# A change to a kernel

A Trainium2 kernel in raw Bass. Each change is traced through the code before it is run; then its result is given, and at the end why.

## The inputs

From the reference program:

~~~python
kernel_name = 'mk_adj_resnorm_d4_adj_64_10cda7'
~~~

The reference program's inputs, by name, type and shape:

~~~text
x: float32 [4096, 64]
adj: float32 [4096, 4096]
L0_gnn_weight: float32 [4, 64, 64]
L1_gnn_W_gat: float32 [64, 64]
L1_gnn_a_gat: float32 [128, 1]
L1_gnn_w_ih_e: float32 [192, 128]
L1_gnn_w_hh_e: float32 [192, 64]
L1_gnn_b_ih_e: float32 [192]
L1_gnn_b_hh_e: float32 [192]
L1_gnn_w_ih_n: float32 [192, 64]
L1_gnn_w_hh_n: float32 [192, 64]
L1_gnn_b_ih_n: float32 [192]
L1_gnn_b_hh_n: float32 [192]
L2_gnn_weight: float32 [64, 64]
L2_gnn_bias: float32 [64]
L3_gnn_weight: float32 [64, 64]
L3_gnn_bias: float32 [64]
~~~

## The kernel

This version passes the check below. Parts that the changes do not touch are left out, as marked.

~~~python
from contextlib import ExitStack
import numpy as np
import concourse.bass as bass
from concourse import mybir
ALU = mybir.AluOpType
ACT = mybir.ActivationFunctionType
AX_X = mybir.AxisListType.X
F32 = mybir.dt.float32
BF16 = mybir.dt.bfloat16
I16 = mybir.dt.int16
U8 = mybir.dt.uint8
P = 128
N = 4096
F = 64
NB = N // P
QC = 1024
NQ = N // QC
GB = 4
NS = NB // GB
HALF = 512
CB = QC // P
# ... lines 22 to 33 left out
DIST_SCALE = 2.0 ** -2
# ... lines 35 to 37 left out
FAR = 2.0 ** 40
def adjacency_stack(nc, adjT, x, xT, cheb_w, gatWT, gat_a2, wieT, wheT, bie, bhe, winT, whnT, bin_, bhn,
                    w2, b2, w3, b3, out):
    adj_slots = adjT.rearrange("(g k p) (q c) -> p g k q c", k=GB, p=P, c=QC)
    codes_dram = nc.dram_tensor("codes", [SLOTS, 2, P, GB * HALF], U8, kind="Internal").ap()
    ctx = ExitStack()
    with ctx:
# ... lines 45 to 48 left out
        ps = ctx.enter_context(nc.psum_tensor("ps", [P, 8, HALF], F32))
        WORK = 26 * 1024
        ring = sb("ring", [P, RING, GB, QC])
        X = sb("X", [P, NB, F])
# ... lines 53 to 55 left out
        turn_in = sb("turn_in", [P, QC])
# ... lines 57 to 59 left out
        stats = sb("stats", [P, 10, NB])
# ... lines 61 to 99 left out
        sets = [carve(2 * GB * QC // 2) for _ in range(2)]
# ... lines 101 to 105 left out
        row_sum = carve(NQ * QC).rearrange("p (q c) -> p q c", c=QC)
        count_in = carve(QC)
        spare = work[:, WORK - 2 * GB * QC:WORK].rearrange("p (r k c) -> p r k c", r=2, k=GB)
        assert at[0] <= WORK - 2 * GB * QC
        more_words = carve(2 * 2 * QC // 2, 0)
        less_words = carve(2 * 2 * QC // 2)
        negs_words = carve(2 * 2 * QC)
# ... lines 113 to 117 left out
        weighted_in = carve(QC)
        hT = carve(QC)[0:F + 1, :]
# ... lines 120 to 126 left out
        decay_rooms = [work[:, WORK - 2 * QC:WORK], ring[:, 1, 0:2, :].rearrange("p k c -> p (k c)"), more_words, less_words]
# ... lines 128 to 131 left out
        MOVE = 96
        U_COLS = 128
        KD = F + 5
        ROWS = 96
        fold_hi = carve(4 * HALF, 0).rearrange("p (i c) -> p i c", c=HALF)
        aggT = carve(N // 2)
        angles = carve(3 * QC).rearrange("p (u c) -> p u c", u=3)
        fold_odd = carve(8 * HALF).rearrange("p (i c) -> p i c", c=HALF)
        assert at[0] == 11 * QC
# ... lines 141 to 143 left out
        UT = dist_region[0:ROWS, :]
        signs_w = dist_region[MOVE:MOVE + 3, 0:N // 2].bitcast(BF16)
        signs_m = dist_region[MOVE:MOVE + 3, N // 2:N].bitcast(BF16)
        VT = carve(N)[0:ROWS, :]
        logs = [stage_words[:], carve(QC), turn_in[:]]
# ... lines 149 to 153 left out
        sums2_in = [turn_in[:]] * 3 + [x_moved_words[:, 0:QC]]
# ... lines 155 to 161 left out
        def own_blocks(slot, s):
            first = slot[:, 0, s * GB * P:(s * GB + 1) * P]
            return bass.AP(first.tensor, first.offset, [first.ap[0], (QC + P, GB), (1, P)])
        UNITS = NQ * (NQ + 1) // 2 * CB
        TURN_OF = (0, 1, 4, 5, 2, 3, 6, 7)
        class Unit:
            def __init__(self, n, J, I, k):
                self.n, self.J, self.I, self.k = n, J, I, k if J == I else TURN_OF[k]
                k = self.k
                self.off = J != I
                self.rows = J * CB + k
                self.log = logs[n % 3]
                self.angle = angles[:, n % 3, :]
                self.banks = 2 * (n % 2)
        off_left = [(J, I, k) for I in range(NQ) for J in range(I) for k in range(CB)]
        own_left = [(I, I, k) for I in range(NQ) for k in range(CB)]
        units, off_units, own_units = [], [], []
        for five in range(UNITS // 5):
            for kind in "OODOD" if five < UNITS // 5 - 1 else "OOODD":
                left, stream = (off_left, off_units) if kind == "O" else (own_left, own_units)
                u = Unit(len(units), *left.pop(0))
                u.place = len(stream)
                stream.append(u)
                units.append(u)
        for stream in (off_units, own_units):
            for u, before, after in zip(stream, [None] + stream, stream[1:] + [None]):
                u.first = not before or before.I != u.I
                u.last = not after or after.I != u.I
        ends = [u for u in units if u.last]
        for stream in (off_units, own_units):
            done = 0
            for u in stream:
                u.kept_before = done
                if u.last:
                    done = ends.index(u) + 1
        for u in units:
            u.sums = 4 if u.off else 5
            u.edges = ring[:, 0, u.place % 4, :] if u.off else ring[:, 1, u.place % 2, :]
        for u in off_units:
            u.offs = u.place
            u.quad = u.place // GB
            u.cols = slice(u.place % GB * P, (u.place % GB + 1) * P)
# ... lines 204 to 212 stand in the diff
        products_end = []
        n = 0
        for quad, end in enumerate(quad_ends):
            n = max(n, end + 3, LAST_AT + 4)
            left = list(range(CB))
            while left:
                turns = sum(units[i].off for i in (n - 1, n - 2) if i < UNITS)
                room = len(left) if end == quad_ends[-1] else 3 if quad < 2 else 2 if turns == 2 else 1
                products[n] += [(quad, c) for c in left[:room]]
                left = left[room:]
                n += 1
            products_end.append(n - 1)
        def unit_at(n):
            return units[n] if 0 <= n < UNITS else None
        def off_at(n):
            u = unit_at(n)
            return u if u and u.off else None
        PAIRS = 2 * NS
        L2_TILES = [(Q, s) for part in ((0, 1, 2, 3), (4, 5), (6, 7)) for Q in (0, 1) for s in part]
        L2_TILES += [(Q, s) for Q in (2, 3) for s in range(NS)]
        def ends_at(Q):
            return L2_TILES.index((Q, NS - 1))
        SUM_AT, READ_AT, SPREAD_AT = (15, 17, 25), (17, 19, 27), (18, 20, 28)
        TURN_AT, OUT_AT = (22, 23, 30), (24, 25)
        FOLD_BANKS = (0, 2, 4, 7)
        GROUPS = ((0, 1), (2,), (3,))
        ROOT_AT, SCALE_AT = (21, 29), (22, 30)
        ACT_ONLY = 12
        def wait_for_room(eng, i):
# ... lines 242 to 323 left out
        bias_added = sem("bias_added")
        ext_steps = sem("ext_steps")
        ext_ready = sem("ext_ready")
        uv_ready = sem("uv_ready")
        ut_copied = sem("ut_copied")
        vt_copied = sem("vt_copied")
        vt_tail_copied = sem("vt_tail_copied")
        signs_copied = sem("signs_copied")
# ... lines 332 to 342 left out
        weighted = sem("weighted")
# ... lines 344 to 374 left out
        class Tile:
            def __init__(self, t):
# ... lines 377 to 386 left out
                self.banks = 4 * (self.turn % 2)
# ... lines 388 to 394 left out
        for a in tiles:
# ... lines 396 to 405 left out
            else:
                a.slot = held.index(want)
# ... lines 408 to 419 left out
        def _(sp):
# ... lines 421 to 452 left out
            for i, (Q, s) in enumerate(L2_TILES):
# ... lines 454 to 456 left out
                src = codes_dram[Q * NS + s:Q * NS + s + 1].rearrange("a h p n -> p (a h) n")
                sp.dma_start(code_in[:, r].rearrange("p h k c -> p h (k c)"), src).then_inc(code_loaded[r], 16)
            def load_off(u):
                r = u.place // 2 % 2
                b = u.J * CB + u.k
                src = adj_slots[:, b // GB:b // GB + 1, b % GB:b % GB + 2, u.I:u.I + 1, :].rearrange(
                    "p a k b c -> p (a k) (b c)")
                sp.dma_start(ring[:, 0, 2 * r:2 * r + 2], src).then_inc(edges_in[0][r], 16)
            def load_own(u):
                src = adj_slots[:, u.rows // GB:u.rows // GB + 1, u.rows % GB, u.I:u.I + 1, :].rearrange(
                    "p a b c -> p (a b c)")
                sp.dma_start(u.edges, src).then_inc(edges_in[1][u.place % 2], 16)
            def load_strip(quad):
                J, I = units[quad_ends[quad]].J, units[quad_ends[quad]].I
                for t in range(2):
                    first = t * HALF + quad % 2 * 2 * P
                    src = adj_slots[:, I * 2:(I + 1) * 2, :, J:J + 1, first:first + 2 * P].rearrange(
# ... lines 474 to 481 left out
            for u in own_units[0:2]:
# ... lines 483 to 485 left out
            turns = [(own_units[i - 2].n + 1, 0, i) for i in range(2, len(own_units))]
            turns += [(off_units[i - 3].n + 1, 1, i) for i in range(4, len(off_units), 2)]
            turns += [(quad_ends[q - 2] + 1, 2, q) for q in range(2, len(quad_ends))]
            for done, kind, i in sorted(turns):
                if kind == 0:
                    sp.wait_ge(gathered, done)
                    load_own(own_units[i])
# ... lines 493 to 499 left out
        def _(pool):
# ... lines 501 to 506 left out
                step(nc.gpsimd.affine_select(out=ap, in_=ap, compare_op=ALU.not_equal, fill=fill, base=base,
                                             pattern=[[-1, width]], channel_multiplier=1))
            step(nc.gpsimd.memset(ident[:], 0.0))
            diagonal(ident[:], 0, 1.0, P)
            step(nc.gpsimd.memset(offdiag[:], 1.0))
            diagonal(offdiag[:], 0, 0.0, P)
            step(nc.gpsimd.memset(offdiag_b[:], 1.0))
            diagonal(offdiag_b[:], 0, 0.0, P)
            step(nc.gpsimd.memset(fold[:], 0.0))
            diagonal(fold[:], 0, 1.0, F)
            diagonal(fold[:], -F, 1.0, F)
            step(nc.gpsimd.memset(minus_ones[:], -1.0))
            step(nc.gpsimd.memset(ones[:], 1.0))
            step(nc.gpsimd.memset(ones_f[:], 1.0))
            step(nc.gpsimd.memset(pick[:], 0.0))
            for i in range(4):
                step(nc.gpsimd.memset(pick[i * 32:i * 32 + 1, 0:1], 0.5))
                step(nc.gpsimd.memset(pick[i * 32:i * 32 + 1, 1:2], -0.5))
            step(nc.gpsimd.memset(w3_pick[:], -1.0 / F))
            for h in range(2):
                diagonal(w3_pick[:, h * F:(h + 1) * F], -1, 1.0 - 1.0 / F, F)
                step(nc.gpsimd.memset(w3_pick[:, (h + 1) * F - 1:(h + 1) * F], 0.0))
            step(nc.gpsimd.memset(code_bias[:], MAX_NEIGH - CODE_BIAS))
            step(nc.gpsimd.memset(later_or_self[:], -1.0))
            step(nc.gpsimd.affine_select(out=later_or_self[:], in_=later_or_self[:], compare_op=ALU.is_gt, fill=0.0,
                                         base=0, pattern=[[-1, P]], channel_multiplier=1))
            diagonal(later_or_self[:], 0, CODE_BIAS, P)
            pool.sem_inc(consts_made, 1)
            for i in range(SLOTS):
                pool.wait_ge(code_loaded[i % RING], (i // RING + 1) * 16)
# ... lines 537 to 542 stand in the diff
                nc.gpsimd.tensor_scalar(signs_w[:, cols], UT[F:F + 3, cols], -FAR / DIST_SCALE, None,
                                        ALU.mult).then_inc(last_signs_copied, 1)
                pool.wait_ge(vt_tail_copied, 4 + h)
                pool.wait_ge(last_signs_copied, 2 * h + 1)
                nc.gpsimd.tensor_copy(signs_m[:, cols], VT[F:F + 3, cols]).then_inc(last_signs_copied, 1)
                pool.wait_ge(last_signs_copied, 2 * h + 2)
            for u in units:
                pool.wait_ge(g_made, u.n + 1)
                if u.off:
                    pool.wait_ge(edges_in[0][u.place // 2 % 2], (u.place // 4 + 1) * 16)
# ... lines 553 to 558 stand in the diff
        @block.tensor
        def _(pe):
            def first(n):
                if n == 0:
                    pe.wait_ge(weights_made, 1)
                if n >= 2:
                    pe.wait_ge(first_read, n - 1)
                pe.wait_ge(xT_in[n // 2], 16)
                for c in range(8):
                    b = n * 8 + c
                    part = xT_parts[n // 2][:, b % (NB // 2) * P:(b % (NB // 2) + 1) * P]
                    mm = nc.tensor.matmul(ps[:, 4 + n % 2, c * F:(c + 1) * F], part, w_first[:], start=True, stop=True)
                mm.then_inc(first_ready, 1)
            def att_weights():
                pe.wait_ge(first_read, 4)
                nc.tensor.matmul(ps[:, 4, 0:2], gatWT_sb[:], gat_a_sb[:], start=True, stop=True)
                nc.tensor.matmul(ps[:, 4, F:2 * F], w3_pick[:], w3_sb[:], start=True, stop=True)
                nc.tensor.matmul(ps[:, 5, 0:3 * F], gatWT_sb[:], winT_sb[:], start=True, stop=True).then_inc(
                    gat_ready, 1)
            def rank(a):
                u = a.ranked % 2
                for j in range(GB):
                    k = GB - 1 - j
                    bank = (2, 3, 6, 7)[k]
                    pe.wait_ge(later_made, a.ranked * GB + j + 1)
                    if j % 2 == 0 and a.ranked:
                        pe.wait_ge(codes_made, 2 * a.ranked - 1 + j // 2)
                    nc.tensor.matmul(ps[:, bank, :], later_or_self[:], mask[:, u, k, :], start=True, stop=False)
                    mm = nc.tensor.matmul(ps[:, bank, :], minus_ones[:], later[:, u, j, :], start=False, stop=True)
                    if j % 2:
# ... lines 589 to 603 left out
            def turn(n):
                last = tiles[n * NS]
                pe.wait_ge(product_copied, 2 * (n + 1))
                for c in range(CB):
                    mm = nc.tensor.matmul(ps[:, last.banks + c // 4, (c % 4) * P:(c % 4 + 1) * P],
                                          turn_in[:, c * P:(c + 1) * P], turn_w[:, last.p, :], start=True, stop=True)
                mm.then_inc(turned, 1)
                if last.p == 1:
# ... lines 612 to 622 left out
            for a in tiles:
# ... lines 624 to 633 left out
                for pair in range(2):
                    for h in range(2):
                        start, stop = a.s == 0 and pair == 0, a.s == NS - 1 and pair == 1
                        cols = slice(h * HALF, (h + 1) * HALF)
                        for i in range(2):
                            k = 2 * pair + i
                            mm = nc.tensor.matmul(ps[i * F:(i + 1) * F, a.banks + h, :], rows_of(a, k),
                                                  a.room[:, k, cols], start=start, stop=stop)
# ... lines 642 to 694 left out
            def hidden(n, blocks):
                pe.wait_ge(sums_weighted, n + 1)
                pe.wait_ge(scores_read, n + 1)
                for c in blocks:
                    bank, cols = 5 + c % 3, slice(c * P, (c + 1) * P)
                    if c >= 3:
                        pe.wait_ge(hid_read, n * CB + c - 2)
                    nc.tensor.matmul(ps[:, bank, :], hT[:, cols], w_hid[:].rearrange("p g n -> p (g n)"),
                                     start=True, stop=True)
                    nc.tensor.matmul(ps[:, bank, 0:3 * F], turn_in[:, cols], w_edge[:], start=False, stop=True,
                                     skip_group_check=True)
                    nc.tensor.matmul(ps[:, bank, 4 * F:7 * F], weighted_in[:, cols], w_att[:], start=False, stop=True,
# ... lines 707 to 721 left out
            for q in range(NQ):
                for m in range(PAIRS):
# ... lines 724 to 742 left out
                    for i in range(2):
# ... lines 744 to 747 left out
                        for h in range(2):
                            cols = slice(h * HALF, (h + 1) * HALF)
                            if start and q:
                                pe.wait_ge(sums_copied[h], 2 * q - 1)
                            nc.tensor.matmul(ps[0:F, h, :], rows, ring[:, r, k, cols], start=start, stop=stop)
                            nc.tensor.matmul(ps[F:P, h, :], rows, negs[:, pair, i, cols], start=start, stop=stop)
                            if start and q:
                                pe.wait_ge(sums_copied[h], 2 * q)
                            for t in range(3):
                                part = parts[:, g * GB + k, t * F:(t + 1) * F]
                                nc.tensor.matmul(ps[0:F, 2 + h, :], part, more[:, pair, i, cols],
                                                 start=start and t == 0, stop=stop and t == 2)
                                mm = nc.tensor.matmul(ps[F:P, 2 + h, :], part, less[:, pair, i, cols],
                                                      start=start and t == 0, stop=stop and t == 2)
                    mm.then_inc(pair_used, 1)
            def decayed(i):
                Q, s = L2_TILES[i]
# ... lines 765 to 769 left out
                if s == 0 and Q < 2:
                    for copied in sums_copied:
                        pe.wait_ge(copied, 2 * NQ)
                if s == 0 and Q == 2:
                    pe.wait_ge(hid_read, NB)
                    pe.wait_ge(support_read, NQ)
                for k in range(GB):
                    for h in range(2):
                        w = decay[i % DECAYS][:, k, h * HALF:(h + 1) * HALF].bitcast(BF16)
                        nc.tensor.matmul(ps[:, 2 * Q + h, :], parts2[:, s * GB + k, 0:2 * F], w,
                                         start=s == 0 and k == 0, stop=False)
                for k in (0, 2):
                    for h in range(2):
                        for t in range(2):
                            w = decay[i % DECAYS][:, k + t, h * HALF:(h + 1) * HALF].bitcast(BF16)
                            mm = nc.tensor.matmul(ps[t * F:(t + 1) * F, 2 * Q + h, :],
# ... lines 786 to 788 left out
            def fold_sums(Q):
                pe.wait_ge(sum2_copied, 2 * (Q + 1))
                for c in range(CB):
                    mm = nc.tensor.matmul(ps[:, FOLD_BANKS[Q], c * F:(c + 1) * F], sums2_in[Q][:, c * P:(c + 1) * P],
# ... lines 793 to 795 left out
            def turn_nodes(n):
# ... lines 797 to 800 left out
                mm.then_inc(uv_ready, 1)
            def wait_for_copies(n):
                pe.wait_ge(ut_copied, n)
                pe.wait_ge(vt_copied, n)
                pe.wait_ge(vt_tail_copied, n)
            def turn_last_nodes(h):
# ... lines 807 to 813 left out
                mm.then_inc(uv_ready, 1)
# ... lines 815 to 830 left out
            def distances(u):
                if u.first:
                    wait_for_copies(COPIED[u.I])
                if u.n >= 2:
                    pe.wait_ge(sum_made, u.n - 1)
                for h in range(2):
                    cols = slice(u.I * QC + h * HALF, u.I * QC + (h + 1) * HALF)
                    mm = nc.tensor.matmul(ps[:, u.banks + h, :], UT[:, u.rows * P:(u.rows + 1) * P], VT[:, cols],
                                          start=True, stop=True)
                mm.then_inc(dist_ready, 1)
            def push_apart(u):
                if u.first:
                    pe.wait_ge(signs_copied, 2 * min(u.I + 1, 3))
                if u.first and u.I == 3:
                    pe.wait_ge(last_signs_copied, 4)
                pe.wait_ge(prod_made, u.n + 1)
                for h in range(2):
                    cols = slice(u.I * QC + h * HALF, u.I * QC + (h + 1) * HALF)
                    mm = nc.tensor.matmul(ps[:, u.banks + h, :], signs_w[:, u.rows * P:(u.rows + 1) * P],
                                          signs_m[:, cols], start=False, stop=True, skip_group_check=True)
                mm.then_inc(far_added, 1)
            def move_x(n):
                bank = 5 if n else 7
                if n:
                    pe.wait_ge(direct_added, [u.n for u in ends].index(MOVED_AT[n] - 3) + 1)
                else:
                    pe.wait_ge(sum2_read, NQ)
                if n >= 2:
                    wait_for_copies(COPIED[n])
                for c in range(CB):
                    b = n * CB + c
                    mm = nc.tensor.matmul(ps[:, bank, c * F:(c + 1) * F], UT[0:F, b * P:(b + 1) * P], w3_sb[:],
                                          start=True, stop=True)
                mm.then_inc(moved_made, 1)
            def turn_g(u, h):
                if h == 0:
                    pe.wait_ge(g_made, u.n + 1)
                if u.offs or h:
                    pe.wait_ge(mirror_weighted, 2 * u.offs + h)
                else:
                    pe.wait_ge(sum2_copied, 2 * NQ)
                for c in range(GB):
                    mm = nc.tensor.transpose(ps[:, 6, c * P:(c + 1) * P],
                                             u.angle[:, (h * GB + c) * P:(h * GB + c + 1) * P], ident[:])
                mm.then_inc(g_turned, 1)
            def gather(u):
                pe.wait_ge(weighted, u.n + 1)
# ... lines 878 to 884 stand in the diff
                    pe.wait_ge(moved_kept, u.I + 1)
                for h in range(2):
                    mm = nc.tensor.matmul(ps[h * F:(h + 1) * F, u.sums, :], points[:, u.rows, :],
                                          u.edges[:, h * HALF:(h + 1) * HALF], start=u.first, stop=u.last)
                mm.then_inc(gathered, 1)
            def mirror_products(quad, c):
                u = units[quad_ends[quad]]
                if c == 0:
                    pe.wait_ge(points_made, 2 * (u.I + 1))
                    pe.wait_ge(mirror_weighted, 2 * GB * (quad + 1))
                    if quad:
                        pe.wait_ge(mirror_added, quad)
                    else:
                        wait_for_copies(COPIED[3])
                for t in range(2):
                    mm = nc.tensor.matmul(ps[t * F:(t + 1) * F, 7, 0:2 * P], points[:, u.I * CB + c, :],
                                          folded[quad % 2][c // 4][:, c % 4, t * 2 * P:(t + 1) * 2 * P],
                                          start=c == 0, stop=c == CB - 1)
                if c == CB - 1:
                    mm.then_inc(mirrored, 1)
            for i in range(12, SLOTS - 1):
                decayed(i)
                if i in SUM_AT:
                    fold_sums(SUM_AT.index(i))
                if i in TURN_AT:
                    turn_nodes(TURN_AT.index(i))
                if i == SLOTS - 3:
                    distances(units[0])
            for n in range(LAST_PERIOD):
                if unit_at(n):
# ... lines 915 to 925 left out
                if n in MOVED_AT:
                    move_x(MOVED_AT.index(n))
# ... lines 928 to 936 left out
            for n in range(NQ):
                for j in range(GB):
                    for h in range(2):
                        cols = slice(n * HALF + j * P, n * HALF + (j + 1) * P)
                        mm = nc.tensor.matmul(ps[:, 2 * n + h, j * P:(j + 1) * P], aggT[h * F:(h + 1) * F, cols],
                                              spread[h * F:(h + 1) * F, :], start=True, stop=True)
                mm.then_inc(agg_turned, 1)
        def copy_product(act, n):
            last = tiles[n * NS]
# ... lines 946 to 948 left out
            nc.scalar.activation(turn_in[:, HALF:QC], ps[:, last.banks + 1, :], ACT.Copy).then_inc(product_copied, 1)
# ... lines 950 to 966 left out
        def _(act):
# ... lines 968 to 1033 left out
            def copy_sums(n):
# ... lines 1035 to 1037 left out
                nc.scalar.activation(weighted_in[:, HALF:QC], ps[:, 1, :], ACT.Copy).then_inc(sums_copied[1], 1)
                nc.scalar.activation(turn_in[:, HALF:QC], ps[:, 3, :], ACT.Copy).then_inc(sums_copied[1], 1)
# ... lines 1040 to 1108 left out
                    if q >= 2 and m == 9:
                        copy_rows(q - 2)
                    if q and m == 10:
                        read_hidden(q - 1, range(4))
                    if q >= 2 and m == 11:
                        read_supports(q - 2)
                        part2(q - 2, 0)
                    if q and m == 11:
                        read_hidden(q - 1, range(4, CB))
                    if q >= 2 and m == 13:
                        part2(q - 2, 1)
                    if q and m == 15:
                        new_state(q - 1)
                    if q >= 2 and m == 15:
                        part2(q - 2, 2)
                    if q == NQ - 1 and m in (12, 14):
                        make_decays((m - 12) // 2)
            def copy_sums2(Q):
                act.wait_ge(decay_used, ends_at(Q) + 1)
                if Q:
                    act.wait_ge(sum2_turned, Q)
                else:
                    act.wait_ge(hid_ready, NB)
                nc.scalar.activation(sums2_in[Q][:, HALF:QC], ps[:, 2 * Q + 1, :], ACT.Copy).then_inc(sum2_copied, 1)
            def root2(g):
                quarters_in = GROUPS[g]
                blocks = slice(quarters_in[0] * CB, (quarters_in[-1] + 1) * CB)
                act.wait_ge(var_made[2], quarters_in[-1] + 1)
                nc.scalar.activation(stats[:, 4, blocks], stats[:, 3, blocks], ACT.Ln).then_inc(root2_made, 1)
                act.wait_ge(root2_made, 2 * g + 1)
# ... lines 1139 to 1150 stand in the diff
            copy_sums(3)
            copy_h(3)
            make_decays(2)
            make_decays(3)
            exps(3)
            make_decays(4)
            make_decays(5)
            root1(2)
            act.preload_act_table_set("exp_and_others")
            copy_rows(2)
            read_hidden(3, range(4))
            read_supports(2)
            part2(2, 0)
            read_hidden(3, range(4, CB))
            make_decays(6)
            part2(2, 1)
            new_state(3)
            make_decays(7)
            part2(2, 2)
            make_decays(8)
            make_decays(9)
            root1(3)
            act.preload_act_table_set("natural_log_exp_and_others")
            make_decays(10)
            copy_rows(3)
            read_supports(3)
            part2(3, 0)
            make_decays(11)
            part2(3, 1)
            make_decays(12)
            part2(3, 2)
            make_decays(13)
            for i in range(14, SLOTS):
                make_decays(i)
                if i in SUM_AT:
# ... lines 1186 to 1195 stand in the diff
                nc.scalar.activation(VT[F:ROWS, cols], ps[MOVE:U_COLS, 7, :], ACT.Copy).then_inc(vt_tail_copied, 1)
            def raise_dist(u):
                act.wait_ge(dist_ready, u.n + 1)
                if u.n >= 3:
                    act.wait_ge(g_made, u.n - 2)
                nc.scalar.activation(u.log, ps[:, u.banks:u.banks + 2, :].rearrange("p h c -> p (h c)"),
                                     ACT.Relu, bias=DIST_SCALE, scale=1.0).then_inc(raised, 1)
            raise_dist(units[0])
            for n in range(LAST_PERIOD):
                v = unit_at(n - 1)
                if v:
                    act.wait_ge(sum_made, v.n + 1)
                    nc.scalar.activation(v.angle, v.angle, ACT.Ln, bias=1.0, scale=2.0 / DIST_SCALE).then_inc(
                        angle_made, 1)
                u = unit_at(n)
                if u:
                    act.wait_ge(prod_made, u.n + 1)
                    nc.scalar.activation(u.log, u.log, ACT.Ln, bias=TINY_PROD, scale=1.0).then_inc(log_made, 1)
                    if u.n >= 3:
                        act.wait_ge(weighted, u.n - 2)
                        w = units[u.n - 3]
                        if w.off:
# ... lines 1218 to 1231 stand in the diff
                    copy_last_nodes((n - LAST_AT) // 2)
            def scale_sums(n):
                act.wait_ge(sums_read, n + 1)
                act.wait_ge(scales_made, 1)
                for c in range(CB):
                    b = n * CB + c
                    ins = nc.scalar.activation(Y[:, b, :], ps[:, 2 * n + c // GB, c % GB * P + F:(c % GB + 1) * P],
                                               ACT.Copy, scale=kc[:, b:b + 1])
                ins.then_inc(sums_scaled, 1)
            def square_move(n):
                act.wait_ge(move_made, n + 1)
                blocks = slice(n * CB, (n + 1) * CB)
                nc.scalar.activation(rooms[1][:, blocks, :], rooms[0][:, blocks, :], ACT.Square).then_inc(
                    move_squared, 1)
            def size_roots(i):
                two = slice(2 * i * CB, 2 * (i + 1) * CB)
                act.wait_ge(size_raised, i + 1)
                nc.scalar.activation(stats[:, 3, two], stats[:, 1, two], ACT.Ln).then_inc(size_act, 1)
                act.wait_ge(size_act, 3 * i + 1)
                nc.scalar.activation(stats[:, 2, two], stats[:, 3, two], ACT.Exp, scale=-0.5).then_inc(size_act, 1)
            def size_decay(i):
                two = slice(2 * i * CB, 2 * (i + 1) * CB)
                act.wait_ge(size_ready, i + 1)
                nc.scalar.activation(stats[:, 3, two], stats[:, 1, two], ACT.Exp, scale=-2.0).then_inc(size_act, 1)
            def square_rows(n):
                act.wait_ge(centred, n + 1)
                blocks = slice(n * CB, (n + 1) * CB)
                nc.scalar.activation(rooms[1][:, blocks, :], Y[:, blocks, :], ACT.Square).then_inc(far_squared, 1)
            def scale_rows(n):
# ... lines 1261 to 1292 left out
        def _(dve):
# ... lines 1294 to 1363 left out
            def copy_product_dve(n):
                last = tiles[n * NS]
# ... lines 1366 to 1368 left out
                V.tensor_copy(turn_in[:, 0:HALF], ps[:, last.banks, :]).then_inc(product_copied, 1)
            def read_turned(n):
                last = tiles[n * NS]
                dve.wait_ge(turned, n + 1)
                turned_rows = ps[:, last.banks:last.banks + 2, :].rearrange("p a (c f) -> p (a c) f", f=2 * F)
                if last.p == 0:
                    V.tensor_copy(T1[:, last.blocks, :], turned_rows[:, :, 0:F])
                if last.p == 1:
                    V.scalar_tensor_tensor(T2[:, last.blocks, :], turned_rows[:, :, 0:F], 2.0, X[:, last.blocks, :],
# ... lines 1378 to 1382 left out
                V.tensor_tensor(Y[:, last.blocks, :], turned_rows[:, :, F:2 * F], Y[:, last.blocks, :],
                                ALU.add).then_inc(turn_read, 1)
                if last.p == 1:
                    dve.wait_ge(counts_turned, n - NQ + 1)
                    V.tensor_copy(degrees[:, last.blocks, :],
                                  ps[:, 2, 0:2 * CB].rearrange("p (c n) -> p c n", n=2)).then_inc(counts_read, 1)
                if last.p == 2:
                    dve.wait_ge(turn_read, n + 1)
                    norm_sums(last.q + 1, T1[:, last.blocks, :])
# ... lines 1392 to 1562 left out
            def centre_rows(l, n):
                step = row_step(l, n, 0)
                blocks = slice(n * CB, (n + 1) * CB)
                dve.wait_ge(layer1_sum if l == 1 else bias_added, n + 1)
                step(V.tensor_reduce(stats[:, 0, blocks], Y[:, blocks, :], AX_X, ALU.add))
                step(V.tensor_scalar(stats[:, 1, blocks], stats[:, 0, blocks], 1.0 / F, None, ALU.mult))
                step(V.tensor_tensor(Y[:, blocks, :], Y[:, blocks, :],
                                     stats[:, 1, blocks].unsqueeze(2).broadcast_to(wide), ALU.subtract))
# ... lines 1571 to 1591 left out
            for q in range(NQ):
                for m in range(PAIRS):
# ... lines 1594 to 1622 left out
                    if q >= 2 and m == 4:
                        centre_rows(1, q - 2)
# ... lines 1625 to 1649 left out
            def copy_sums2(Q):
                dve.wait_ge(decay_used, ends_at(Q) + 1)
                if Q:
                    dve.wait_ge(sum2_turned, Q)
                else:
                    dve.wait_ge(hid_ready, NB)
                V.tensor_copy(sums2_in[Q][:, 0:HALF], ps[:, 2 * Q, :]).then_inc(sum2_copied, 1)
# ... lines 1657 to 1669 left out
                dve.wait_ge(ext_steps, 1)
                step(V.scalar_tensor_tensor(tmp, inv, -0.5, var, ALU.mult, ALU.mult))
                step(V.tensor_tensor(tmp, tmp, inv, ALU.mult))
                step(V.scalar_tensor_tensor(inv, tmp, 1.5, inv, ALU.add, ALU.mult))
                step(V.tensor_tensor(room2, total, inv, ALU.mult))
                step(V.tensor_tensor(norm2, room2, inv, ALU.mult))
                step(V.tensor_scalar(gap, norm2, -1.0, 1.0, ALU.mult, ALU.add))
                step(V.scalar_tensor_tensor(room2, gap, -1.0, gap, ALU.mult, ALU.max))
                step(V.tensor_scalar(room2, room2, TINY_GAP, None, ALU.max))
                step(V.reciprocal(U[:, blocks, U_A], room2))
            def scale2_words(g):
                step, blocks = scale2_step(g * SCALE2_STEPS + 9), blocks_of(g)
                inv, norm2, gap, row_scale = (stats[:, i, blocks] for i in (5, 6, 7, 9))
                u_a, u_b = U[:, blocks, U_A], U[:, blocks, U_B]
                step(V.tensor_tensor(row_scale, inv, u_a, ALU.mult))
                step(V.tensor_tensor(u_b, norm2, u_a, ALU.mult))
                step(V.tensor_tensor(U[:, blocks, U_E], u_b, u_a, ALU.add))
                step(V.tensor_scalar(U[:, blocks, U_POS], gap, 0.0, None, ALU.is_ge))
                step(V.tensor_scalar(U[:, blocks, U_NEG], gap, 0.0, None, ALU.is_lt))
                step(V.tensor_scalar(U[:, blocks, MOVE + 1], U[:, blocks, U_NEG], 0.5, None, ALU.mult))
                step(V.tensor_scalar(U[:, blocks, MOVE + 2], U[:, blocks, U_POS], 0.5, None, ALU.mult))
                step(V.tensor_scalar(U[:, blocks, MOVE + 3], u_a, -0.5, None, ALU.mult))
                step(V.tensor_scalar(U[:, blocks, MOVE + 4], u_b, -0.5, None, ALU.mult))
            def scale2_rows(g):
                for n in GROUPS[g]:
                    rows = slice(n * CB, (n + 1) * CB)
                    V.tensor_tensor(U[:, rows, 0:F], Y[:, rows, :],
                                    stats[:, 9, rows].unsqueeze(2).broadcast_to(wide), ALU.mult).then_inc(ext_ready, 1)
            def scale2(g):
                scale2_roots(g)
# ... lines 1700 to 1710 stand in the diff
                blocks = slice(Q * CB, (Q + 1) * CB)
                V.tensor_tensor(Y[:, blocks, :], ps[:, FOLD_BANKS[Q], :].rearrange("p (c f) -> p c f", f=F), Y[:, blocks, :],
                                ALU.add).then_inc(sum2_read, 1)
# ... lines 1714 to 1720 stand in the diff
            score_gate(3)
            share_gate(3)
            centre_rows(1, 2)
            row_spread(1, 2)
            weigh_sums(3)
            scale_rows1(2)
            rest2(2, 0)
            reset_gate(3)
            raw_gate(3)
            rest2(2, 1)
            update_gate(3)
            join_gate(3)
            end_gate(3)
            centre_rows(1, 3)
            row_spread(1, 3)
            scale_rows1(3)
            V.memset(U[:, :, F:U_COLS], 0.0).then_inc(ext_steps, 1)
            rest2(3, 0)
            make_decays(12)
            rest2(3, 1)
            make_decays(13)
            for i in range(14, SLOTS):
                make_decays(i)
                if i in SUM_AT:
# ... lines 1745 to 1750 stand in the diff
                    scale2(SCALE_AT.index(i))
                if i in OUT_AT:
                    copy_nodes(OUT_AT.index(i))
            gap = stats[:, 7, :]
            gap = stats[:, 7, :]
            def multiply(u):
                dve.wait_ge(raised, u.n + 1)
                V.scalar_tensor_tensor(u.log, ps[:, u.banks:u.banks + 2, :].rearrange("p h c -> p (h c)"), 0.0, u.log,
                                       ALU.max, ALU.mult).then_inc(prod_made, 1)
            def mirror_weights(u, h):
                dve.wait_ge(g_turned, 2 * u.offs + h + 1)
                if u.place % GB == 0 and h == 0:
                    dve.wait_ge(strip_in[u.quad % 2], (u.quad // 2 + 1) * 32)
                    if u.quad >= 2:
                        dve.wait_ge(mirrored, u.quad - 1)
                V.tensor_tensor(folded[u.quad % 2][h][:, :, u.cols], ps[:, 6, :].rearrange("p (b c) -> p b c", c=P),
                                strip(u.quad)[:, h * GB:(h + 1) * GB, u.cols], ALU.mult).then_inc(mirror_weighted, 1)
            sums_added = [0, 0]
            summed = set()
            def wait_for_sums():
                for added, times in zip((direct_added, mirror_added), sums_added):
                    if times:
                        dve.wait_ge(added, times)
            def add_sums(part, width, bank):
                sums = aggT[:, part * 2 * P:part * 2 * P + width]
                parts_in = {part, part + width // (2 * P) - 1}
                if parts_in & summed:
                    assert parts_in <= summed
                    return V.tensor_tensor(sums, sums, bank, ALU.add)
                summed.update(parts_in)
                return V.tensor_copy(sums, bank)
            def add_direct(u):
                dve.wait_ge(gathered, u.n + 1)
                wait_for_sums()
                add_sums(2 * u.I, HALF, ps[:, u.sums, :]).then_inc(direct_added, 1)
# ... lines 1786 to 1801 left out
                V.tensor_copy(kc[:, blocks], U[:, blocks, U_A]).then_inc(scale_steps, 1)
            def make_scales():
                step = steps_on(scale_steps, NQ)
                dve.wait_ge(scale_steps, NQ)
                step(V.tensor_scalar(kx, edge_sum[:], 1e-8, None, ALU.max))
                step(V.reciprocal(stats[:, 0, :], kx))
                step(V.tensor_scalar(kx, gap, MIN_NORM, -0.5, ALU.max, ALU.mult))
                step(V.tensor_tensor(kx, kx, stats[:, 0, :], ALU.mult))
                step(V.tensor_tensor(kc, kc, kx, ALU.mult))
                step(V.tensor_tensor(kc, kc, gap, ALU.mult))
                V.tensor_scalar(kc, kc, -DIST_SCALE, None, ALU.mult).then_inc(scales_made, 1)
            multiply(units[0])
            make_points(0)
            for n in range(LAST_PERIOD):
                v = unit_at(n - 3)
                if v and v.last:
                    add_direct(v)
                if n - 1 in products_end[:-1]:
                    quad = products_end.index(n - 1)
                    add_mirror(quad, units[quad_ends[quad]])
                v = unit_at(n - 1)
                if v:
                    dve.wait_ge(angle_made, v.n + 1)
                    dve.wait_ge(inv_made, v.n + 1)
                    V.scalar_tensor_tensor(v.angle, v.angle, ANGLE_CLIP, v.log, ALU.min, ALU.mult).then_inc(g_made, 1)
                if off_at(n - 2):
                    mirror_weights(units[n - 2], 0)
                u = unit_at(n)
                if u:
                    dve.wait_ge(root_made, u.n + 1)
# ... lines 1832 to 1848 stand in the diff
                if n == 6:
                    scale2_words(2)
                if n == 7:
                    scale2_rows(2)
                if n - 1 in MOVED_AT:
                    keep_moved(MOVED_AT.index(n - 1))
                if n in (LAST_AT + 1, LAST_AT + 3):
                    copy_last_nodes((n - LAST_AT) // 2)
                if n in POINTS_AT:
                    make_points(POINTS_AT.index(n) + 1)
                if n == SCALES_AT:
                    make_scales()
                if ROWS_AT <= n < ROWS_AT + NQ:
                    norm_rows(2, n - ROWS_AT)
            add_mirror(len(quad_ends) - 1, units[quad_ends[-1]])
            dve.wait_ge(direct_added, len(ends))
            dve.wait_ge(mirror_added, len(quad_ends))
            dve.wait_ge(normed[2], NQ)
            dve.wait_ge(scales_made, 1)
            step = steps_on(tail_steps)
            move, room = rooms
            def move_rows(n):
                blocks = slice(n * CB, (n + 1) * CB)
                sums = ps[:, 2 * n:2 * n + 2, :].rearrange("p h (c f) -> p (h c) f", f=2 * F)[:, :, 0:F]
                dve.wait_ge(agg_turned, n + 1)
                step(V.tensor_tensor(room[:, blocks, 0:F - 1], X[:, blocks, 1:F], sums[:, :, 0:F - 1], ALU.mult))
                step(V.tensor_scalar(room[:, blocks, F - 1:F], sums[:, :, F - 1:F], -0.5, None, ALU.mult))
                dve.sem_inc(sums_read, 1)
                step(V.tensor_reduce(stats[:, 0, blocks], room[:, blocks, :], AX_X, ALU.add))
                step(V.tensor_tensor(stats[:, 0, blocks], stats[:, 0, blocks], kx[:, blocks], ALU.mult))
# ... lines 1879 to 1982 left out
~~~

## The check

Each version is built for the chip and then run in the instruction-level simulator with its race detector on. The run must end, and the outputs must be finite and agree with the reference within bounds. A version can fail by a data race, a semaphore race, a deadlock, NaN or inf, wrong values, a read of memory that it has not written, or a refusal by the build. The simulator fills memory that was never written with NaN and refuses most reads of bytes that still belong to an earlier tile.

## Change 1, to the kernel above

~~~diff
--- before.py
+++ after.py
@@ -204,9 +204,9 @@
         quad_ends = [u.n for u in off_units if u.place % GB == GB - 1]
         LAST_PERIOD = UNITS + 3
         COPIED = (1, 2, 3, 5)
-        MOVED_AT = [3] + [u.n + 3 for u in own_units if u.last and u.I < NQ - 1]
+        MOVED_AT = [6] + [u.n + 3 for u in own_units if u.last and u.I < NQ - 1]
         LAST_AT = 8
-        POINTS_AT = [4, 14, 32]
+        POINTS_AT = [1, 14, 32]
         SCALES_AT = 48
         ROWS_AT = 50
         products = [[] for _ in range(LAST_PERIOD)]
@@ -537,6 +537,15 @@
                 wait_for_room(pool, i)
                 nc.gpsimd.tensor_scalar(decay[i % DECAYS][:, 3, :].rearrange("p (h c) -> p h c", h=2),
                                         code_in[:, i % RING, :, 3, :], 128.0, None, ALU.mult).then_inc(decay_pool, 1)
+            def copy_third_signs():
+                cols = slice(2 * QC, 3 * QC)
+                pool.wait_ge(ut_copied, 3)
+                nc.gpsimd.tensor_scalar(signs_w[:, cols], UT[F:F + 3, cols], -FAR / DIST_SCALE, None,
+                                        ALU.mult).then_inc(signs_copied, 1)
+                pool.wait_ge(vt_tail_copied, 3)
+                pool.wait_ge(signs_copied, 5)
+                nc.gpsimd.tensor_copy(signs_m[:, cols], VT[F:F + 3, cols]).then_inc(signs_copied, 1)
+                pool.wait_ge(signs_copied, 6)
             def copy_last_signs(h):
                 cols = slice(3 * QC + h * HALF, 3 * QC + (h + 1) * HALF)
                 pool.wait_ge(ut_copied, 4 + h)
@@ -553,6 +562,9 @@
                 else:
                     pool.wait_ge(edges_in[1][u.place % 2], (u.place // 2 + 1) * 16)
                 nc.gpsimd.tensor_tensor(u.edges, u.edges, u.angle, ALU.mult).then_inc(weighted, 1)
+                if u.n == 2:
+                    pool.wait_ge(weighted, u.n + 1)
+                    copy_third_signs()
                 if u.n in (LAST_AT + 3, LAST_AT + 5):
                     pool.wait_ge(weighted, u.n + 1)
                     copy_last_signs((u.n - LAST_AT - 3) // 2)
@@ -878,7 +890,6 @@
                 pe.wait_ge(points_made, 2 * (u.J + 1))
                 if u.n == 0:
                     wait_for_copies(3)
-                    pe.wait_ge(signs_copied, 6)
                 if u.first and u.kept_before:
                     pe.wait_ge(direct_added, u.kept_before)
                 if u.first and not u.off and u.I:
@@ -1139,12 +1150,18 @@
                 nc.scalar.activation(stats[:, 5, blocks], stats[:, 4, blocks], ACT.Exp, scale=-0.5).then_inc(
                     root2_made, 1)
             def copy_nodes(n):
-                act.wait_ge(vt_copied, n + 1)
+                act.wait_ge(uv_ready, n + 1)
                 cols = slice(n * QC, (n + 1) * QC)
                 banks = ps[:, 2 * n:2 * n + 2, :].rearrange("p h c -> p (h c)")
                 nc.scalar.activation(UT[:, cols], banks[0:ROWS], ACT.Copy, scale=-2.0 * DIST_SCALE).then_inc(
                     ut_copied, 1)
+            def copy_tails(n):
+                cols = slice(n * QC, (n + 1) * QC)
+                banks = ps[:, 2 * n:2 * n + 2, :].rearrange("p h c -> p (h c)")
                 nc.scalar.activation(VT[F:ROWS, cols], banks[MOVE:U_COLS], ACT.Copy).then_inc(vt_tail_copied, 1)
+            def copy_signs(n):
+                cols = slice(n * QC, (n + 1) * QC)
+                banks = ps[:, 2 * n:2 * n + 2, :].rearrange("p h c -> p (h c)")
                 nc.scalar.activation(signs_w[:, cols], banks[F:F + 3], ACT.Copy, scale=2.0 * FAR).then_inc(
                     signs_copied, 1)
                 nc.scalar.activation(signs_m[:, cols], banks[MOVE:MOVE + 3], ACT.Copy).then_inc(signs_copied, 1)
@@ -1186,10 +1203,13 @@
                     copy_sums2(SUM_AT.index(i))
                 if i in ROOT_AT:
                     root2(ROOT_AT.index(i))
+                if i in OUT_AT:
+                    copy_nodes(OUT_AT.index(i))
                 if i - 1 in OUT_AT:
-                    copy_nodes(OUT_AT.index(i - 1))
+                    copy_tails(OUT_AT.index(i - 1))
+                    copy_signs(OUT_AT.index(i - 1))
             def copy_last_nodes(h):
-                act.wait_ge(vt_copied, 4 + h)
+                act.wait_ge(uv_ready, 4 + h)
                 cols = slice(3 * QC + h * HALF, 3 * QC + (h + 1) * HALF)
                 nc.scalar.activation(UT[:, cols], ps[0:ROWS, 7, :], ACT.Copy, scale=-2.0 * DIST_SCALE).then_inc(
                     ut_copied, 1)
@@ -1218,14 +1238,15 @@
                             act.wait_ge(g_turned, 2 * w.offs + 2)
                     act.wait_ge(log_made, u.n + 1)
                     nc.scalar.activation(u.angle, u.log, ACT.Exp, scale=0.5).then_inc(root_made, 1)
+                if n == 0:
+                    copy_nodes(2)
                 if unit_at(n + 1):
                     raise_dist(units[n + 1])
                 if u:
                     nc.scalar.activation(u.log, u.log, ACT.Exp, scale=-0.5).then_inc(inv_made, 1)
                 if n == 0:
                     copy_sums2(NQ - 1)
-                if n == 1:
-                    copy_nodes(2)
+                    copy_tails(2)
                 if n == 4:
                     root2(2)
                 if n in (LAST_AT + 1, LAST_AT + 3):
@@ -1700,11 +1721,11 @@
                 scale2_words(g)
                 scale2_rows(g)
             def copy_nodes(n):
-                dve.wait_ge(uv_ready, n + 1)
+                dve.wait_ge(ut_copied, n + 1)
                 V.tensor_copy(VT[0:F, n * QC:(n + 1) * QC],
                               ps[0:F, 2 * n:2 * n + 2, :].rearrange("p h c -> p (h c)")).then_inc(vt_copied, 1)
             def copy_last_nodes(h):
-                dve.wait_ge(uv_ready, 4 + h)
+                dve.wait_ge(ut_copied, 4 + h)
                 V.tensor_copy(VT[0:F, 3 * QC + h * HALF:3 * QC + (h + 1) * HALF], ps[0:F, 7, :]).then_inc(vt_copied, 1)
             def read_sums2(Q):
                 dve.wait_ge(sum2_turned, Q + 1)
@@ -1714,7 +1735,6 @@
                 dve.wait_ge(sum2_read, Q + 1)
                 V.tensor_tensor(Y[:, blocks, :], Y[:, blocks, :], b2_sb[:].unsqueeze(1).broadcast_to(wide),
                                 ALU.add).then_inc(bias_added, 1)
-                centre_rows(2, Q)
             copy_sums(3)
             join_gate(2)
             end_gate(2)
@@ -1745,6 +1765,7 @@
                     copy_sums2(SUM_AT.index(i))
                 if i in READ_AT:
                     read_sums2(READ_AT.index(i))
+                    centre_rows(2, READ_AT.index(i))
                 if i in SPREAD_AT:
                     row_spread(2, SPREAD_AT.index(i))
                 if i in SCALE_AT:
@@ -1832,17 +1853,19 @@
                     dve.wait_ge(far_added, u.n + 1)
                     V.scalar_tensor_tensor(u.angle, ps[:, u.banks:u.banks + 2, :].rearrange("p h c -> p (h c)"), 0.0,
                                            u.angle, ALU.max, ALU.add).then_inc(sum_made, 1)
+                if n == 0:
+                    copy_nodes(2)
                 if unit_at(n + 1):
                     multiply(units[n + 1])
                 if off_at(n - 2):
                     mirror_weights(units[n - 2], 1)
                 if n == 0:
                     copy_sums2(NQ - 1)
-                if n == 1:
-                    copy_nodes(2)
                 if n == 2:
                     read_sums2(NQ - 1)
                 if n == 3:
+                    centre_rows(2, NQ - 1)
+                if n == 4:
                     row_spread(2, NQ - 1)
                 if n == 5:
                     scale2_roots(2)
~~~

### Trace

1. Hunks in order.
 - Constants: `MOVED_AT[0]` 3→6 and `POINTS_AT[0]` 4→1, affecting `move_x(0)` (bank 7), `keep_moved(0)` and `make_points(1)`.
 - GpSimd: new `copy_third_signs`, called after unit 2, touching `signs_w`, `signs_m`, `UT`, `VT` columns 2048..3071 and `signs_copied`.
 - PE `gather`: drops `pe.wait_ge(signs_copied, 6)` at unit 0.
 - ACT `copy_nodes`: now waits on `uv_ready`, and is split into `copy_nodes`, `copy_tails`, `copy_signs`.
 - ACT slot loop: `copy_nodes` at 24, 25; tails and signs at 25, 26. `copy_last_nodes` waits on `uv_ready`.
 - ACT periods: `copy_nodes(2)` and `copy_tails(2)` at n=0 in place of n=1.
 - DVE `copy_nodes` and `copy_last_nodes` wait on `ut_copied`. `centre_rows` leaves `read_sums2`. `copy_nodes(2)` moves to n=0, `centre_rows(2, 3)` to n=3, `row_spread(2, 3)` to n=4.

2. Handshake reversal. Before: PE `uv_ready`, then DVE `vt_copied`, then ACT. After: PE `uv_ready`, then ACT `ut_copied`, then DVE. ACT no longer waits for DVE here, so no cycle of two arises. DVE still follows the matmuls transitively, because `ut_copied` n+1 comes from an ACT read that waited for `uv_ready` n+1. For the last halves `uv_ready` 4+h leads to `ut_copied` 4+h; three quarters precede, so h=0 is the fourth increment of each. The counts match.

3. Can ACT and DVE now collide in a PSUM bank? ACT's `UT` copy reads `banks[0:ROWS]`, partitions 0..95, and DVE's 0..63 read is ordered behind it. Then `copy_tails` reads 96..127 and `copy_signs` reads 64..66, with no wait for DVE's read of 0..63. Those are quadrants 3 and 2 against quadrants 0 and 1. The Trainium skill's PSUM page states that accesses to different quadrants of one bank do not collide. The last halves have the same split in bank 7: `ps[MOVE:U_COLS, 7, :]` against `ps[0:F, 7, :]`. The partition slices separate them.

4. Slot loop progress. `turn_nodes` runs on PE at 22, 23, 30. ACT at i=24 waits for `uv_ready` 1, which PE issues after `decayed(22)`; slot 22's decays precede on every engine. At i=25 ACT needs `uv_ready` 2, from PE's slot 23. DVE at 24, 25 needs `ut_copied` 1, 2, issued by ACT in those slots. ACT then runs tails and signs 0 at 25, and 1 at 26. The ACT sequence per quarter is still UT, tail, signs. `distances(units[0])` at slot 29 waits for all three copy semaphores at 2; `vt_tail_copied` 2 follows signs 0 on ACT's FIFO queue, so banks 0, 1 are free. Unit 0's `push_apart` waits for `signs_copied` 4. Its place relative to `distances(units[1])` is in lines left out, but signs 1 followed tail 1 before the change too.

5. Period 0. ACT: `prod_made` 1, log, root, `copy_nodes(2)` on `uv_ready` 3, `raise_dist(units[1])`, inverse, `copy_sums2(3)`, `copy_tails(2)`. PE's `turn_nodes(2)` is in slot 30, before its periods; its `ext_ready` comes from `scale2(1)` in DVE's slot 30, also before DVE's periods. DVE: `root_made` 1, `far_added` 1, sum, `copy_nodes(2)` on `ut_copied` 3, `multiply(units[1])` on `raised` 2. ACT reaches `ut_copied` 3 and `raised` 2 without waiting for DVE's n=0 sum. No cycle shows.

6. Does the earlier third-quarter write hit live bytes? It now precedes ACT's and DVE's wait `decay_used` 32 in `copy_sums2(3)`. `decay_rooms` are `work` words 24576..26623, a part of `ring`, and words 0..4095 (`more_words`, `less_words`). The carves from `fold_hi` to `fold_odd` run to `at[0] == 11 * QC` = 11264 before `VT = carve(N)`, so `VT` is past words 0..4095. The carve of `dist_region` is left out, as is the home of `parts2`, so complete disjointness cannot be printed; quarters 0 and 1 of both targets were already written while decays were live. Nothing shown overlaps.

7. Third signs. Are the values the same? `UT` holds psum × (-2 × `DIST_SCALE`); multiplying by `-FAR / DIST_SCALE` gives psum × 2 × `FAR`, the scale in `copy_signs`. Powers of two introduce no extra rounding. `VT[F:F + 3]` was filled by ACT from `banks[MOVE:U_COLS]`, so its first three rows are the old source of `signs_m`. Both operands lie in SBUF; the operation form is that of `copy_last_signs`. Columns 2048..3071 of the BF16 view end within 4096.

8. Two engines now increment `signs_copied`. ACT gives 4 (quarters 0, 1). GpSimd adds only after `ut_copied` 3, which ACT completes after those four on its strict FIFO queue. Hence its wait for 5 can be met only by its own first increment, and 6 by its second. `push_apart` waits 2 for I=0, 4 for I=1 and 6 for I=2. The first I=2 off unit is place 8, n=13; GpSimd posts 6 after unit 2. No ambiguous increment remains.

9. The removed wait in `gather`. It protected banks 4, 5 (`u.sums`) from the ACT signs read of quarter 2. That read is gone: GpSimd reads SBUF. `wait_for_copies(3)` covers ACT UT, DVE VT and ACT tail, the only reads left of those banks. That closes the deletion.

10. Layer norm shift. `centre_rows(2, Q)` is called directly after `read_sums2` for Q=0..2, so those are identical. For Q=3: read at n=2, centre at 3, spread at 4. ACT's `root2(2)` at n=4 waits for `var_made[2]` 4. DVE's spread at n=4 follows `multiply(units[5])`, whose `raised` 6 ACT issues before `root2`. `scale2_roots(2)` at n=5, words at 6, rows at 7 follow in order.

11. `make_points(1)` at n=1: its inputs from group (0, 1) were scaled at slot 22, and `copy_sums2(3)` on DVE at n=0 has already waited for all decays. The body is mostly left out; the printed end reads `U[:, blocks, U_A]` and counts `scale_steps`. `make_points(0)` still runs first, so `points_made` keeps its order.

12. `move_x(0)` at n=6: `sum2_read` 4 comes at DVE n=2. Bank 7 is then read by `keep_moved(0)` at DVE n=7, which now stands after `scale2_rows(2)` in that period, where it used to run at n=4. `turn_last_nodes(0)` writes bank 7 near `LAST_AT` = 8. Does it wait for `moved_kept`, or only for `ext_ready`? Its waits are left out. If it waits for `ext_ready` alone, that wait would not cover `keep_moved(0)`'s read of bank 7 in the new order. `gather` shows the author using `moved_kept` to guard bank 5, but this line is unseen and no failure can be concluded from it. The other indices, from 22 for `MOVED_AT[1]` on, are unchanged, so the list stays ascending.

13. Weighing: no printed line fails. The riskiest new access in view is the third quarter's PSUM reads against `gather`, closed by `wait_for_copies(3)`; the mixed `signs_copied` is closed by `pool.wait_ge(ut_copied, 3)`. The remaining doubt is bank 7 between `keep_moved(0)` and `turn_last_nodes(0)`, which would be a data race. The forecast is a pass.

Verdict before the run: it passes the check (chance of passing: 69 in 100).

### Result

The version passed the check.

## Why change 1 passed

A near version failed with a data race:

~~~text
RaceCondition: Single-core race (core 0)
READ(stats) without proper synchronization with prior op WRITE(stats) which is DVE instruction #1070, but this READ is only synchronized with DVE instructions through #1066.
Prior Instruction I-13247 : DVE TensorReduce wait:S[bias_added]>=4 out=[dt.float32@stats_set+24:[[320, 128], [1, 8]]] in=[dt.float32@Y_set+1536:[[2048, 128], [64, 8], [1, 64]]] op=AluOpType.add axis=AxisListType.X  update:S[row_steps2]++1
[cut]
~~~

From that version to this one:

~~~diff
--- before.py
+++ after.py
@@ -1736,5 +1736,4 @@
                 V.tensor_tensor(Y[:, blocks, :], Y[:, blocks, :], b2_sb[:].unsqueeze(1).broadcast_to(wide),
                                 ALU.add).then_inc(bias_added, 1)
-                centre_rows(2, Q)
             copy_sums(3)
             join_gate(2)
@@ -1767,4 +1766,5 @@
                 if i in READ_AT:
                     read_sums2(READ_AT.index(i))
+                    centre_rows(2, READ_AT.index(i))
                 if i in SPREAD_AT:
                     row_spread(2, SPREAD_AT.index(i))
~~~

The place most easily broken is the fourth quarter's `centre_rows`. Period 3 now runs `centre_rows(2, NQ - 1)` itself, so `read_sums2(NQ - 1)` in period 2 must no longer do so. Deleting `centre_rows(2, Q)` from `read_sums2` ensures that. The call added beside `read_sums2(READ_AT.index(i))` keeps quarters 0 to 2. Each quarter is centred exactly once.

The near version kept the call inside, so quarter 3 was centred twice, in periods 2 and 3. The message fits: the prior writer is a `TensorReduce` waiting `S[bias_added]>=4`, that is `n + 1` for n = 3, writing `stats_set+24`, block 3 × 8, and incrementing `row_steps2`. A reader was synchronised only through DVE #1066, while that write is #1070.

Likely the writer is the second pass's reduce and the reader its `tensor_scalar`: both passes use `row_step(l, n, 0)`, so the second pass's waits would be values the first had already reached. The body of `row_step` is left out and the reader is cut from the message.

The rule the message points to: a read needs a wait or an explicit drain covering the latest write. The reader's engine is cut from the message; if it is the Vector engine too, the rule still holds, since the Trainium skill states that the DRAIN after every op of this engine does not make a same-engine read-after-write safe. Before the change, the call inside `read_sums2` was the sole one per quarter.

On a chip. No chip run of this version is shown, and a pass in the simulator leaves that open.

The trace in hindsight. The forecast was right. Step 10 came nearest: "read at n=2, centre at 3, spread at 4" gives the schedule the change needs, but does not ask whether quarter 3 could be centred twice, which is how the near version broke. Steps 2, 8 and 9 close the reversed handshake, the shared `signs_copied` and the deleted wait with printed lines. Steps 6, 11 and 12 rest partly on left-out lines and say so. The pass settles step 12's doubt over bank 7 for the simulated run: no race was reported. The waits of `turn_last_nodes` remain unprinted.

To carry over. When a call is moved out of a helper to its call sites, count its runs per index over every caller. If its waits are absolute step counts, a second run may find them already met.
